# A change to a kernel

A Trainium2 kernel in Tile for eight cores. Each change is traced through the code before it is run; then its result is given, and at the end why.

## The inputs

From the reference program:

~~~python
kernel_name = 'mk_flamingo_gated_d1_seqx_r8_1554b9'
~~~

The reference program's inputs, by name, type and shape, before any split over the cores:

~~~text
x: bfloat16 [64, 64, 256]
ctx_2048: bfloat16 [64, 64, 256]
g_xattn: bfloat16 [1]
g_ffn: bfloat16 [1]
L0_ffn_w_router: bfloat16 [256, 16]
L0_ffn_w_gate: bfloat16 [16, 256, 128]
L0_ffn_w_up: bfloat16 [16, 256, 128]
L0_ffn_w_down: bfloat16 [16, 128, 256]
L0_ffn_w_sh_gate: bfloat16 [256, 704]
L0_ffn_w_sh_up: bfloat16 [256, 704]
L0_ffn_w_sh_down: bfloat16 [704, 256]
L0_ffn_w_sh_expert_gate: bfloat16 [256, 1]
~~~

## The kernel

This version passes the check below.

~~~python
import numpy as np
import ml_dtypes
from concourse import mybir
from concourse.libnrt import (
    PhysicalAddress,
    get_dma_mask_from_physical,
)
BF = mybir.dt.bfloat16
F32 = mybir.dt.float32
ACTF = mybir.ActivationFunctionType
ALU = mybir.AluOpType
AX = mybir.AxisListType
ENG = mybir.EngineType
NT = 4
NH = 2
ORDER = """
bn1 kt0 bn0 kt1 ag1 ag0 sm0 kT0@v kT1@a eps0 bn2 km0@a pw1_0 sm2 bn3 sm1 ag2 ag3 eps1
kt2 ap1_0 pw1_1 ap1_1 qt0 kT2@v km1@a qT0@v V3 qt1 ap1_3 ss0 qT1@v ap1_2 V0 kt3 mxa0 qt2
km2@g tgx mxb0 ss1 kT3@a qT2@a qt3 mxa1 nt0 tm0 tgf nm0@a tt0 mxb1 ts0 km3@g ss2 qT3@v
ex0 tm1 mxa2 tt1 nt1 av0 mxb2 nm1@a ts1 rc0 V2 sm3 mu0 ex1 ss3 tm2 V1 mxa3 tt2 du3_1
ad0@g mxb3 nt2 av1 nm2@a b2_0 nt3 ts2 rc1 g2_0 nm3@a e2_0 tm3 mu1 ex2 pw0 tt3 ts3 ad1@g
du2_1 l2_0 ex3 ht0 av2 b2_1 hc0@v g2_1 rc2 tbl av3 e2_1 mu2 gu0_2 pw1 rc3 ad2@g l2_1 mu3
ht1 gu0_0 si0_2 b2_2 ad3@g hc1@a g2_2 a1_0_2 gu0_10 si0_0 e2_2 b2_3 pw2 g2_3 lo1 gu0_4
a1_0_0 si0_10 lc1@v l2_2 a1_0_10 lo0 gu0_8 si0_4 lc0@v a1_0_4 R0_5 gu0_6 si0_8 R0_16
R0_1 e2_3 R0_3 pw3 R0_2 R0_4 a1_0_8 ht2 gu0_7 si0_6 R0_6@v l2_3 hc2@a R0_7 R0_8 lo2
a1_0_6 ht3 gu0_3 si0_7 R0_9 lc2@a hc3@v R0_10 a1_0_7 lo3 gu1_2 si0_3 R0_11 lc3@v R0_12
R1_1 R1_5 R1_16 R0_13 R1_2 gu1_3 a1_0_3 si1_2 R1_6@g R0_14@v a1_1_2 gu1_9 si1_3 R0_15
R1_3 a1_1_3 R1_4 gu1_1 si1_9 R1_8 R0_17 R1_9 R1_7 R1_10 a1_1_9 cp0 gu1_0 si1_1 R1_11
ct0@v R1_12 a1_1_1 gu1_6 si1_0 R1_13 R1_14@v R1_15 gu1_7 a1_1_0 si1_6 R1_17 a1_1_6 cp1
accA gu0_1 si1_7 ct1@v a1_1_7 gu0_5 si0_1 a1_0_1 gu1_8 si0_5 a1_0_5 gu1_10 si1_8
a2_0_0@v a2_0_1@v gu0_9 si1_10 a1_1_8 a2_0_4@g a1_1_10 dn0_1 si0_9 gu1_4 a2_0_2@v
a2_0_3@g a1_0_9 a2_0_8@v dn0_2 si1_4 a2_0_7@g a2_0_6@v dn0_3 a2_0_5@v a2_0_10@v dn0_5
a1_1_4 a2_1_2@g dn0_4 a2_1_3@v dn0_8 a2_0_9@v a2_1_4@g a2_1_1@v dn0_10 a2_1_7@v dn0_9
a2_1_9@v a2_1_8@v a2_1_10@g dn0_6 a2_1_0@v dn0_7 dn0_0 a2_1_6@g gu1_5 finA accB0 dn1_0_7
si1_5 dn1_0_2 dn1_0_4 dn1_0_0 a1_1_5 dn1_0_1 dn1_0_9 a2_1_5@v dn1_0_8 dn1_0_3 dn1_0_5
dn1_0_10 dn1_0_6 accB1a dn1_a_7 dn1_a_9 finB0 dn1_a_3 dn1_a_0 dn1_a_4 dn1_a_1 dn1_a_8
dn1_a_5 dn1_a_10 dn1_a_6 dn1_a_2 accB1b dn1_b_5 dn1_b_2 finB1a dn1_b_0 dn1_b_8 dn1_b_9
dn1_b_1 dn1_b_4 dn1_b_6 dn1_b_10 dn1_b_3 dn1_b_7 finB1b
"""
def input_shard_spec():
    b = ("core_a", "core_b", "hbm")
    return {"x": (b, None, None), "ctx_2048": (b, None, None)}
def _consts():
    c = np.zeros((128, 404), np.float32)
    c[:, 0:128] = np.eye(128)
    c[:, 128:256] = 200.0 * np.eye(128)
    p = np.arange(128)
    q = p % 64
    k = np.arange(64)
    c[:, 256:320] = np.where(k[None, :] > q[:, None], -200.0, 0.0)
    for j in range(4):
        c[:, 320 + j] = ((p % 64) // 16 == j).astype(np.float32)
    c[:, 324:340] = np.arange(16)[None, :]
    c[:, 340:404] = np.where(q[:, None] > k[None, :], -200.0, 0.0)
    return c.astype(ml_dtypes.bfloat16)
def _selectors():
    c = np.zeros((128, 8, 64), np.float32)
    for r in range(2):
        c[64 * r + np.arange(8), np.arange(8), :] = 1.0
    return c.reshape(128, 512).astype(ml_dtypes.bfloat16)
def kernel(tc, ins, outs):
    nc = tc.nc
    ins = {k: v[tuple(slice(None) for _ in v.shape)] for k, v in ins.items()}
    out = outs[0][:, :, :]
    x = ins["x"].flatten_outer_dims()
    ctx = ins["ctx_2048"].flatten_outer_dims()
    consts = nc.inline_tensor(_consts(), name="attn_consts")
    selectors = nc.inline_tensor(_selectors(), name="attn_selectors")
    from contextlib import ExitStack
    with ExitStack() as es:
        cp = es.enter_context(tc.sbuf_pool(name="const", bufs=1))
        wp = es.enter_context(tc.sbuf_pool(name="work", bufs=4))
        ap_ = es.enter_context(tc.sbuf_pool(name="act", bufs=6))
        a1p = es.enter_context(tc.sbuf_pool(name="act1", bufs=22))
        a2p = es.enter_context(tc.sbuf_pool(name="act2", bufs=22))
        ps_sc = es.enter_context(tc.psum_pool(name="ps_sc", bufs=3))
        ps_w = es.enter_context(tc.psum_pool(name="ps_w", bufs=2))
        land = cp.tile([128, 8, NT, 256], BF, name="land")
        cc = es.enter_context(
            tc.collective(
                replica_groups=[list(range(8))], shared_outs=[land[:]], sems=3
            )
        )
        xt = cp.tile([128, NT, 256], BF, name="xt")
        kt_in = cp.tile([128, NT, 256], BF, name="kt_in")
        cst = cp.tile([128, 404], BF, name="cst")
        xv = x.rearrange("(t p) d -> p t d", p=128)
        cv = ctx.rearrange("(t p) d -> p t d", p=128)
        nc.scalar.dma_start(out=cst[:], in_=consts[:, :])
        nc.sync.dma_start(out=xt[:, 0:2, :], in_=xv[:, 0:2, :])
        nc.sync.dma_start(out=kt_in[:, 0:2, :], in_=cv[:, 0:2, :])
        nc.sync.dma_start(out=xt[:, 2:4, :], in_=xv[:, 2:4, :])
        nc.sync.dma_start(out=kt_in[:, 2:4, :], in_=cv[:, 2:4, :])
        vraw = cp.tile([128, 8, 256], BF, name="vraw")
        cb_v = ctx.rearrange("(b k) d -> k b d", k=64)
        for d in range(2):
            nc.sync.dma_start(out=vraw[64 * d : 64 * d + 64, :, :], in_=cb_v)
        sel = cp.tile([128, 8, 64], BF, name="sel")
        nc.scalar.dma_start(out=sel[:].rearrange("p a k -> p (a k)"), in_=selectors[:, :])
        gx = cp.tile([128, 1], BF, name="gx")
        gf = cp.tile([128, 1], BF, name="gf")
        nc.sync.dma_start(out=gx[:], in_=ins["g_xattn"].unsqueeze(0).to_broadcast([128, 1]))
        nc.sync.dma_start(out=gf[:], in_=ins["g_ffn"].unsqueeze(0).to_broadcast([128, 1]))
        wr = cp.tile([128, 2, 17], BF, name="wr")
        nc.sync.dma_start(
            out=wr[:, :, 0:16],
            in_=ins["L0_ffn_w_router"].rearrange("(p k) e -> p k e", k=2),
        )
        nc.sync.dma_start(
            out=wr[:, :, 16:17],
            in_=ins["L0_ffn_w_sh_expert_gate"].rearrange("(p k) e -> p k e", k=2),
        )
        wg = cp.tile([128, 16, 2, 128], BF, name="wg")
        wu = cp.tile([128, 16, 2, 128], BF, name="wu")
        wd = cp.tile([128, 16, 256], BF, name="wd")
        wsg = cp.tile([128, 2, 640], BF, name="wsg")
        wsu = cp.tile([128, 2, 640], BF, name="wsu")
        wsx = cp.tile([128, 2, 2, 64], BF, name="wsx")
        wsd = cp.tile([128, 6, 256], BF, name="wsd")
        gv = ins["L0_ffn_w_gate"].rearrange("e (p k) f -> p e k f", k=2)
        uv = ins["L0_ffn_w_up"].rearrange("e (p k) f -> p e k f", k=2)
        dv = ins["L0_ffn_w_down"].rearrange("e f h -> f e h")
        wsdv = ins["L0_ffn_w_sh_down"]
        for c in range(4):
            s = slice(4 * c, 4 * c + 4)
            nc.sync.dma_start(out=wg[:, s], in_=gv[:, s])
            nc.sync.dma_start(out=wu[:, s], in_=uv[:, s])
        for i, (dst, src) in enumerate(
            ((wsg, ins["L0_ffn_w_sh_gate"]), (wsu, ins["L0_ffn_w_sh_up"]))
        ):
            nc.sync.dma_start(
                out=dst[:], in_=src.rearrange("(p k) f -> p k f", k=2)[:, :, 0:640]
            )
            nc.sync.dma_start(
                out=wsx[:, :, i], in_=src.rearrange("(p k) f -> p k f", k=2)[:, :, 640:704]
            )
        for c in range(2):
            s = slice(8 * c, 8 * c + 8)
            nc.sync.dma_start(out=wd[:, s], in_=dv[:, s])
        nc.sync.dma_start(
            out=wsd[:, 0:5, :], in_=wsdv[0:640, :].rearrange("(t p) h -> p t h", p=128)
        )
        nc.sync.dma_start(out=wsd[64:128, 5, :], in_=wsdv[640:704, :])
        ident = cst[:, 0:128]
        ident200 = cst[:, 128:256]
        maskneg = cst[:, 256:320]
        masknegT = cst[:, 340:404]
        zz = cp.tile([128, 512], BF, name="zz")
        nc.vector.memset(zz[:], 0.0)
        mhalf = cp.tile([128, 2], F32, name="mhalf")
        nc.vector.memset(mhalf[:], -0.5)
        warm = cp.tile([128, 2], F32, name="warm")
        nc.scalar.activation(warm[:], mhalf[:], ACTF.Exp)
        vd = cp.tile([128, 8, 8, 2, 17], BF, name="vd")
        nc.gpsimd.memset(vd[:], 0.0)
        for d in range(2):
            ps = slice(64 * d, 64 * d + 64)
            nc.gpsimd.memset(vd[ps, :, :, d, 16:17], 1.0)
        a2t = [cp.tile([128, 2, 256], BF, name=f"a2t{h}") for h in range(NH)]
        for h in range(NH):
            nc.vector.memset(a2t[h][0:64, 1, :], 0.0)
        nc.vector.memset(wsd[0:64, 5, :], 0.0)
        hm32 = cp.tile([128, 4], F32, name="hm32")
        nc.vector.tensor_copy(hm32[:], cst[:, 320:324])
        iota = cp.tile([128, 16], F32, name="iota")
        nc.gpsimd.tensor_copy(iota[:], cst[:, 324:340])
        tgx = cp.tile([128, 1], F32, name="tgx")
        tgf = cp.tile([128, 1], F32, name="tgf")
        x1 = cp.tile([128, NT, 256], F32, name="x1")
        hT = cp.tile([128, NH, 2, 256], BF, name="hT")
        lg = cp.tile([128, NT, 17], F32, name="lg")
        nmxs = [cp.tile([128, 2, 64], BF, name=f"nmx{t}") for t in range(NT)]
        for t in range(NT):
            nc.vector.memset(nmxs[t][:], 0.0)
        cb = [cp.tile([128, 17, 256], BF, name=f"cb{h}") for h in range(NH)]
        V, P, A = nc.vector, nc.gpsimd, nc.scalar
        step = {}
        T = {}
        def on(*names):
            def reg(f):
                for n in names:
                    step[n] = f
                return f
            return reg
        def copy(eng, dst, src):
            if eng is A:
                A.copy(dst, src)
            else:
                eng.tensor_copy(dst, src)
        def attention(t):
            h, i = t // 2, t % 2
            qsl = [slice(0, 64), slice(64, 128)]
            @on(f"bn{t}")
            def _(e):
                if ("st", h) not in T:
                    T["st", h] = wp.tile([128, 2, 6], F32, name="sta")
                    T["mv", h] = wp.tile([128, 2, 2], F32, name="mva")
                    T["rs", h] = wp.tile([128, 2], F32, name="rsa")
                V.bn_stats(T["st", h][:, i], xt[:, t, :])
            @on(f"ag{t}")
            def _(e):
                V.bn_aggr(T["mv", h][:, i], T["st", h][:, i])
            if i == 1:
                @on(f"eps{h}")
                def _(e):
                    V.tensor_scalar(T["rs", h][:], T["mv", h][:, :, 1], 1e-5, None, ALU.add)
                @on(f"pw1_{h}")
                def _(e):
                    P.tensor_tensor(T["rs", h][:], T["rs", h][:], mhalf[:], ALU.pow)
            @on(f"kt{t}")
            def _(e):
                T["kps", t] = ps_w.tile([128, 2, 128], BF, name="kps", tag="w")
                for g in range(2):
                    nc.tensor.transpose(
                        T["kps", t][:, g, :], kt_in[:, t, 128 * g : 128 * g + 128], ident
                    )
            @on(f"kT{t}")
            def _(e):
                T["kT", t] = wp.tile([128, 2, 128], BF, name="kT")
                copy(e, T["kT", t][:], T["kps", t][:])
            @on(f"nb1_{t}")
            def _(e):
                T["nb", t] = wp.tile([128, 1], F32, name="nba")
                V.scalar_tensor_tensor(
                    T["nb", t][:],
                    T["mv", h][:, i, 0:1],
                    -1.0,
                    T["rs", h][:, i : i + 1],
                    ALU.mult,
                    ALU.mult,
                )
            @on(f"nb2_{t}")
            def _(e):
                T["nb2", t] = wp.tile([128, 1], F32, name="nbb")
                V.scalar_tensor_tensor(
                    T["nb2", t][:],
                    T["mv2", t][:, 0:1],
                    -1.0,
                    T["rs2", t][:],
                    ALU.mult,
                    ALU.mult,
                )
            @on(f"km{t}")
            def _(e):
                kT = T["kT", t]
                km = T["km", t] = wp.tile([128, 4, 2, 128], BF, name="km")
                if e is V:
                    for j in range(4):
                        V.tensor_scalar(km[:, j], kT[:], hm32[:, j : j + 1], None, ALU.mult)
                elif e is A:
                    for j in range(4):
                        A.activation(
                            km[:, j], kT[:], ACTF.Identity, scale=hm32[:, j : j + 1]
                        )
                else:
                    e.tensor_tensor(
                        km[:].rearrange("p j g k -> p j (g k)"),
                        kT[:]
                        .rearrange("p g k -> p (g k)")
                        .unsqueeze(1)
                        .to_broadcast([128, 4, 256]),
                        cst[:, 320:324].unsqueeze(2).to_broadcast([128, 4, 256]),
                        ALU.mult,
                    )
            @on(f"ap1_{t}")
            def _(e):
                mv, rs = T["mv", h], T["rs", h]
                T["hn", t] = wp.tile([128, 256], BF, name="hn")
                if ("nb", t) in T:
                    A.activation(
                        T["hn", t][:],
                        xt[:, t, :],
                        ACTF.Identity,
                        bias=T["nb", t][:, 0:1],
                        scale=rs[:, i : i + 1],
                    )
                    return
                V.tensor_scalar(
                    T["hn", t][:],
                    xt[:, t, :],
                    mv[:, i, 0:1],
                    rs[:, i : i + 1],
                    ALU.subtract,
                    ALU.mult,
                )
            @on(f"qt{t}")
            def _(e):
                T["qps", t] = ps_w.tile([128, 2, 128], BF, name="qps", tag="w")
                for g in range(2):
                    nc.tensor.transpose(
                        T["qps", t][:, g, :], T["hn", t][:, 128 * g : 128 * g + 128], ident
                    )
            @on(f"qT{t}")
            def _(e):
                T["qT", t] = wp.tile([128, 2, 128], BF, name="qT")
                copy(e, T["qT", t][:], T["qps", t][:])
            def mask(dst, m):
                for c in qsl:
                    for r in range(2):
                        nc.tensor.matmul(
                            dst[c, r],
                            ident200[qsl[r], qsl[r]],
                            m[qsl[r]].unsqueeze(1).to_broadcast([64, 8, 64]),
                            start=True,
                            stop=True,
                            skip_group_check=True,
                        )
            @on(f"sm{t}")
            def _(e):
                T["sc", t] = ps_sc.tile([128, 2, 2, 4, 64], F32, name="sc", tag="sc")
                mask(T["sc", t][:].rearrange("p r a b k -> p r (a b) k"), maskneg)
            @on(f"ss{t}")
            def _(e):
                km, qT, sc = T["km", t], T["qT", t], T["sc", t]
                for g in range(2):
                    for b in range(2):
                        for r in range(2):
                            nc.tensor.matmul(
                                sc[qsl[b], r, g],
                                qT[qsl[r], g, qsl[b]],
                                km[qsl[r], :, g, qsl[b]],
                                start=False,
                                stop=True,
                                skip_group_check=True,
                            )
            def row_max(r):
                V.tensor_reduce(
                    nmxs[t][:, r, 0:8],
                    T["sc", t][:, r].rearrange("p a b k -> p (a b) k"),
                    AX.X,
                    ALU.max,
                    negate=True,
                )
            on(f"mxa{t}")(lambda e: row_max(0))
            on(f"mxb{t}")(lambda e: row_max(1))
            @on(f"nt{t}")
            def _(e):
                T["nps", t] = ps_w.tile([128, 128], BF, name="nps", tag="w")
                nc.tensor.transpose(
                    T["nps", t][:], nmxs[t][:].rearrange("p r a -> p (r a)"), ident
                )
            @on(f"nm{t}")
            def _(e):
                T["nmT", t] = wp.tile([128, 128], BF, name="nmT")
                copy(e, T["nmT", t][:], T["nps", t][:])
            @on(f"tm{t}")
            def _(e):
                T["sct", t] = ps_sc.tile([128, 2, 2, 2, 2, 64], F32, name="sct", tag="sc")
                mask(T["sct", t][:].rearrange("p r g j b q -> p r (g j b) q"), masknegT)
            @on(f"tt{t}")
            def _(e):
                km, qT, sct = T["km", t], T["qT", t], T["sct", t]
                for g in range(2):
                    for b in range(2):
                        for jp in range(2):
                            for d in range(2):
                                for r in range(2):
                                    nc.tensor.matmul(
                                        sct[qsl[d], r, g, jp, b],
                                        km[qsl[r], 2 * jp + d, g, qsl[b]],
                                        qT[qsl[r], g, qsl[b]],
                                        start=False,
                                        stop=True,
                                        skip_group_check=True,
                                    )
            @on(f"ts{t}")
            def _(e):
                nmT, sct = T["nmT", t], T["sct", t]
                for g in range(2):
                    for jp in range(2):
                        for d in range(2):
                            for r in range(2):
                                nc.tensor.matmul(
                                    sct[qsl[d], r, g, jp].rearrange("p b q -> p (b q)"),
                                    sel[qsl[r], 4 * g + 2 * jp + d, :],
                                    nmT[qsl[r], :],
                                    start=False,
                                    stop=True,
                                    skip_group_check=True,
                                )
            @on(f"ex{t}")
            def _(e):
                T["pT", t] = wp.tile([128, 2, 2, 2, 128], BF, name="pT")
                A.activation(
                    T["pT", t][:].rearrange("p r g j q -> p (r g j q)"),
                    T["sct", t][:].rearrange("p r g j b q -> p (r g j b q)"),
                    ACTF.Exp,
                    scale=0.25,
                )
            @on(f"V{t}")
            def _(e):
                bs = slice(2 * t, 2 * t + 2)
                for d in range(2):
                    P.tensor_copy(
                        vd[qsl[d], bs, :, d, 0:16],
                        vraw[qsl[d], bs, :].rearrange(
                            "p b (m d e) -> p b m d e", d=2, e=16
                        )[:, :, :, d, :],
                    )
            @on(f"av{t}")
            def _(e):
                pT = T["pT", t]
                av = T["av", t] = ps_w.tile([128, 16, 17], F32, name="av", tag="w")
                for r in range(2):
                    for g in range(2):
                        for jp in range(2):
                            m = 4 * g + 2 * r + jp
                            for b in range(2):
                                nc.tensor.matmul(
                                    av[qsl[b], 2 * m : 2 * m + 2, :].rearrange(
                                        "p a e -> p (a e)"
                                    ),
                                    pT[:, r, g, jp, qsl[b]],
                                    vd[:, 2 * t + b, m].rearrange("p a e -> p (a e)"),
                                    start=True,
                                    stop=True,
                                )
            @on(f"rc{t}")
            def _(e):
                T["rsum", t] = wp.tile([128, 16], F32, name="rsum")
                V.reciprocal(T["rsum", t][:], T["av", t][:, :, 16])
            @on(f"mu{t}")
            def _(e):
                V.scalar_tensor_tensor(
                    x1[:, t].rearrange("p (h e) -> p h e", e=16),
                    T["av", t][:, :, 0:16],
                    tgx[:, 0:1],
                    T["rsum", t][:].unsqueeze(2).to_broadcast([128, 16, 16]),
                    ALU.mult,
                    ALU.mult,
                )
            @on(f"ad{t}")
            def _(e):
                e.tensor_tensor(x1[:, t], x1[:, t], xt[:, t], ALU.add)
            @on(f"b2_{t}")
            def _(e):
                T["st2", t] = wp.tile([128, 6], F32, name="stb")
                V.bn_stats(T["st2", t][:], x1[:, t])
            @on(f"g2_{t}")
            def _(e):
                T["mv2", t] = wp.tile([128, 2], F32, name="mvb")
                V.bn_aggr(T["mv2", t][:], T["st2", t][:])
            @on(f"e2_{t}")
            def _(e):
                T["rs2", t] = wp.tile([128, 1], F32, name="rsb")
                V.tensor_scalar(T["rs2", t][:], T["mv2", t][:, 1:2], 1e-5, None, ALU.add)
            @on(f"pw{t}")
            def _(e):
                P.tensor_tensor(T["rs2", t][:], T["rs2", t][:], mhalf[:, 0:1], ALU.pow)
            @on(f"l2_{t}")
            def _(e):
                T["h2", t] = wp.tile([128, 256], BF, name="h2")
                if ("nb2", t) in T:
                    A.activation(
                        T["h2", t][:],
                        x1[:, t],
                        ACTF.Identity,
                        bias=T["nb2", t][:, 0:1],
                        scale=T["rs2", t][:, 0:1],
                    )
                    return
                V.tensor_scalar(
                    T["h2", t][:],
                    x1[:, t],
                    T["mv2", t][:, 0:1],
                    T["rs2", t][:, 0:1],
                    ALU.subtract,
                    ALU.mult,
                )
            @on(f"ht{t}")
            def _(e):
                T["hps", t] = ps_w.tile([128, 2, 128], BF, name="hps", tag="w")
                h2v = T["h2", t][:].rearrange("p (c k) -> p k c", k=2)
                for k in range(2):
                    nc.tensor.transpose(T["hps", t][:, k, :], h2v[:, k, :], ident)
            tsl = slice(128 * i, 128 * i + 128)
            @on(f"hc{t}")
            def _(e):
                copy(e, hT[:, h, :, tsl], T["hps", t][:])
            @on(f"lo{t}")
            def _(e):
                T["lps", t] = ps_w.tile([128, 17], F32, name="lps", tag="w")
                for k in range(2):
                    nc.tensor.matmul(
                        T["lps", t][:],
                        hT[:, h, k, tsl],
                        wr[:, k, :],
                        start=(k == 0),
                        stop=(k == 1),
                    )
            @on(f"lc{t}")
            def _(e):
                copy(e, lg[:, t], T["lps", t][:])
        @on("du1_", "du2_", "du3_", "du4_")
        def _(e):
            dm = ps_w.tile([128, 512], F32, name="dm", tag="w")
            nc.tensor.matmul(dm[:], zz[:, 0:128], zz[:], start=True, stop=True)
        on("tgx")(lambda e: A.activation(tgx[:], gx[:], ACTF.Tanh))
        on("tbl")(lambda e: A.activation(warm[:, 0:1], mhalf[:, 0:1], ACTF.Silu))
        on("tgf")(lambda e: A.activation(tgf[:], gf[:], ACTF.Tanh))
        def routing(h):
            m8 = cp.tile([128, 2, 8], F32, name=f"m8{h}")
            i8 = cp.tile([128, 2, 8], mybir.dt.uint32, name=f"i8{h}")
            i4 = cp.tile([128, 2, 4], F32, name=f"i4{h}")
            w4 = cp.tile([128, 2, 4], F32, name=f"w4{h}")
            wn = cp.tile([128, 2, 4], F32, name=f"wn{h}")
            s4 = cp.tile([128, 2], F32, name=f"s4{h}")
            sg_ = cp.tile([128, 2, 1], F32, name=f"sg{h}")
            oh = cp.tile([128, 2, 4, 16], F32, name=f"oh{h}")
            cmb = cp.tile([128, 2, 128], BF, name=f"cmb{h}")
            V.memset(cmb[:], 0.0)
            cm = cp.tile([128, 2, 16], F32, name=f"cm{h}")
            cT = cp.tile([17, 256], BF, name=f"cT{h}")
            ls = slice(2 * h, 2 * h + 2)
            def max8(e):
                for i in range(2):
                    V.max(m8[:, i], lg[:, 2 * h + i, 0:16])
            def idx8(e):
                for i in range(2):
                    V.max_index(i8[:, i], m8[:, i], lg[:, 2 * h + i, 0:16])
            steps = [
                max8,
                idx8,
                lambda e: V.tensor_tensor(
                    w4[:],
                    m8[:, :, 0:4],
                    m8[:, :, 0:1].to_broadcast([128, 2, 4]),
                    ALU.subtract,
                ),
                lambda e: A.activation(w4[:], w4[:], ACTF.Tanh, scale=0.5),
                lambda e: A.activation(sg_[:], lg[:, ls, 16:17], ACTF.Tanh, scale=0.5),
                lambda e: e.tensor_copy(i4[:], i8[:, :, 0:4]),
                lambda e: V.tensor_tensor(
                    oh[:],
                    iota[:].unsqueeze(1).unsqueeze(1).to_broadcast([128, 2, 4, 16]),
                    i4[:].unsqueeze(3).to_broadcast([128, 2, 4, 16]),
                    ALU.is_equal,
                ),
                lambda e: V.tensor_scalar(wn[:], w4[:], -1.0, 1.0, ALU.mult, ALU.add),
                lambda e: V.reciprocal(wn[:], wn[:]),
                lambda e: V.scalar_tensor_tensor(
                    w4[:], w4[:], 1.0, wn[:], ALU.add, ALU.mult
                ),
                lambda e: V.tensor_reduce(s4[:], w4[:], AX.X, ALU.add),
                lambda e: V.reciprocal(s4[:], s4[:]),
                lambda e: V.tensor_tensor(
                    w4[:], w4[:], s4[:].unsqueeze(2).to_broadcast([128, 2, 4]), ALU.mult
                ),
                lambda e: e.tensor_tensor(
                    oh[:],
                    oh[:],
                    w4[:].unsqueeze(3).to_broadcast([128, 2, 4, 16]),
                    ALU.mult,
                ),
                lambda e: V.tensor_reduce(
                    cm[:], oh[:].rearrange("p i f e -> p i e f"), AX.X, ALU.add
                ),
                lambda e: V.tensor_scalar(
                    cmb[:, :, 16:17], sg_[:], 0.5, 0.5, ALU.mult, ALU.add
                ),
                lambda e: V.tensor_copy(cmb[:, :, 0:16], cm[:]),
            ]
            for n, f in enumerate(steps):
                on(f"R{h}_{n + 1}")(f)
            @on(f"cp{h}")
            def _(e):
                T["cps", h] = ps_w.tile([128, 2, 128], BF, name="cps", tag="w")
                for i in range(2):
                    nc.tensor.transpose(T["cps", h][:, i, :], cmb[:, i, :], ident)
            @on(f"ct{h}")
            def _(e):
                copy(e, cT[:], T["cps", h][0:17].rearrange("p i q -> p (i q)"))
                cd = nc.dram_tensor(f"comb_dram{h}", [17, 256], BF)
                nc.sync.dma_start(out=cd[:, :], in_=cT[:])
                for e0, e1 in ((0, 4), (4, 10), (10, 17)):
                    nc.sync.dma_start(
                        out=cb[h][:, e0:e1].rearrange("p e q -> p (e q)"),
                        in_=cd[e0:e1, :]
                        .rearrange("e q -> (e q)")
                        .partition_broadcast(128),
                    )
        ob = cp.tile([128, NT, 256], BF, name="ob")
        outv = out.flatten_outer_dims().rearrange("(r t p) d -> p r t d", r=8, p=128)
        groups = []
        for ep in range(8):
            groups.append([(wg[:, e], wu[:, e], wd[:, e, :], e) for e in (2 * ep, 2 * ep + 1)])
        for sp in range(3):
            grp = []
            for s in range(2 * sp, min(2 * sp + 2, 5)):
                fs = slice(128 * s, 128 * s + 128)
                grp.append((wsg[:, :, fs], wsu[:, :, fs], wsd[:, s, :], 16))
            groups.append(grp)
        NG = len(groups)
        EARLY = 4
        def ffn(h, gi):
            grp = groups[gi]
            if h == 0 and gi < EARLY:
                grp = groups[gi - gi % 2] + groups[gi - gi % 2 + 1]
            early = h == 0 and gi < EARLY
            nb, nt = len(grp), 128 if early else 256
            tail = int(nb == 1)
            up = slice(64, 128)
            tok = slice(128 * (gi % 2), 128 * (gi % 2) + 128) if early else slice(0, 256)
            @on(f"gu{h}_{gi}")
            def _(e):
                gu = T["gu", h, gi] = ps_sc.tile(
                    [128, 2 + tail, nb, nt], F32, name="gu", tag="sc"
                )
                if tail:
                    for k in range(2):
                        nc.tensor.matmul(
                            gu[:, 2, 0],
                            wsx[:, k].rearrange("p w f -> p (w f)"),
                            hT[:, h, k, tok],
                            start=(k == 0),
                            stop=(k == 1),
                        )
                for w in range(2):
                    for i in range(nb):
                        for k in range(2):
                            nc.tensor.matmul(
                                gu[:, w, i],
                                grp[i][w][:, k, :],
                                hT[:, h, k, tok],
                                start=(k == 0),
                                stop=(k == 1),
                            )
            @on(f"si{h}_{gi}")
            def _(e):
                T["sg", h, gi] = ap_.tile([128, nb + tail, nt], BF, name="sg")
                sg, gu = T["sg", h, gi], T["gu", h, gi]
                A.activation(sg[:, 0:nb], gu[:, 0], ACTF.Silu)
                if tail:
                    A.activation(sg[up, 1], gu[0:64, 2, 0], ACTF.Silu)
            @on(f"a1_{h}_{gi}")
            def _(e):
                T["a1", h, gi] = a1p.tile([128, nb + tail, nt], BF, name="a1")
                a1, sg, gu = T["a1", h, gi], T["sg", h, gi], T["gu", h, gi]
                V.tensor_tensor(a1[:, 0:nb], gu[:, 1], sg[:, 0:nb], ALU.mult)
                if tail:
                    V.tensor_tensor(a1[up, 1], gu[up, 2, 0], sg[up, 1], ALU.mult)
            @on(f"a2_{h}_{gi}")
            def _(e):
                T["a2", h, gi] = (
                    a2t[h] if tail else a2p.tile([128, nb, nt], BF, name="a2")
                )
                a1, a2, e0 = T["a1", h, gi], T["a2", h, gi], grp[0][3]
                if e0 == 16:
                    c_ = cb[h][:, 16:17, tok].to_broadcast([128, nb, nt])
                else:
                    c_ = cb[h][:, e0 : e0 + nb, tok]
                e.tensor_tensor(a2[:, 0:nb], a1[:, 0:nb], c_, ALU.mult)
                if tail:
                    e.tensor_tensor(a2[up, 1], a1[up, 1], cb[h][up, 16], ALU.mult)
            def down(acc, qs, cols=slice(0, 256)):
                left[acc] -= 1
                for i in range(nb + tail):
                    for n, q in enumerate(qs):
                        nc.tensor.matmul(
                            T[acc][:, gi % 2 if early else n, :],
                            T["a2", h, gi][:, i, 128 * q : 128 * q + 128],
                            (wsd[:, 5, :] if i == nb else grp[i][2])[:, cols],
                            start=(left[acc] == NG - 1 and i == 0 and n == 0),
                            stop=(left[acc] == 0 and i == nb + tail - 1),
                            skip_group_check=True,
                        )
            if h == 0:
                on(f"dn0_{gi}")(lambda e: down("accA", (0,) if early else (0, 1)))
            else:
                on(f"dn1_0_{gi}")(lambda e: down("accB0", (0,)))
                on(f"dn1_a_{gi}")(lambda e: down("accB1a", (1,), slice(0, 128)))
                on(f"dn1_b_{gi}")(lambda e: down("accB1b", (1,), slice(128, 256)))
        left = {}
        def accumulator(acc, t0, n, c0=0, c1=256):
            left[acc] = NG
            @on(acc)
            def _(e):
                T[acc] = ps_w.tile([128, n, c1 - c0], F32, name=acc, tag="w")
            @on("fin" + acc[3:])
            def _(e):
                V.scalar_tensor_tensor(
                    ob[:, t0 : t0 + n, c0:c1],
                    T[acc][:],
                    tgf[:, 0:1],
                    x1[:, t0 : t0 + n, c0:c1],
                    ALU.mult,
                    ALU.add,
                )
        for t in range(NT):
            attention(t)
        for h in range(NH):
            routing(h)
            for gi in range(NG):
                ffn(h, gi)
        accumulator("accA", 0, 2)
        accumulator("accB0", 2, 1)
        accumulator("accB1a", 3, 1, 0, 128)
        accumulator("accB1b", 3, 1, 128, 256)
        def send(idx, t0, n, c0=0, c1=256, store=True):
            ts = slice(t0, t0 + n)
            for arm in tc.SwitchCoreId([ENG.Pool, ENG.SP]):
                rank = arm.logical % 8
                base = arm.logical - rank
                if rank != 0:
                    ph = logical_to_phys(base, arm.node_id_4)
                    pa = PhysicalAddress.from_phys(ph, node_id=arm.node_id_4)
                    cc.remote_dma(
                        land[:, rank, ts, c0:c1],
                        ob[:, ts, c0:c1],
                        remote_sem=cc.sems[idx],
                        pid=pa.pnc,
                        routing_id=pa.rid,
                        dma_engine_mask=get_dma_mask_from_physical(arm.pa.phys, ph),
                    )
                elif store:
                    if idx == 0:
                        cc.wait_entry_barrier(synchronizes=[land[:]])
                    total = 0
                    for r in range(1, 8):
                        ps = logical_to_phys(base + r, arm.node_id_4)
                        total += bin(
                            get_dma_mask_from_physical(ps, arm.pa.phys)
                        ).count("1")
                    if c0:
                        total *= 2
                    nc.sync.dma_start(out=outv[:, 0, ts, :], in_=ob[:, ts, :])
                    cc.wait_inc(cc.sems[idx], total, acquire=[land[:, :, ts, :]])
                    for t in range(t0, t0 + n):
                        nc.sync.dma_start(
                            out=outv[:, 1:8, t, :], in_=land[:, 1:8, t, :]
                        )
        engines = {"a": A, "v": V, "g": P}
        with tc.manual_schedule(
            engines={ENG.PE, ENG.Activation, ENG.DVE, ENG.Pool}
        ):
            dm = ps_w.tile([128, 512], F32, name="dm", tag="w")
            for _ in range(6):
                nc.tensor.matmul(dm[:], zz[:, 0:128], zz[:], start=True, stop=True)
            for word in ORDER.split():
                name, _, eng = word.partition("@")
                step[name.rstrip("0123456789") if name[:2] == "du" else name](
                    engines.get(eng)
                )
        send(0, 0, 2)
        send(1, 2, 1)
        send(2, 3, 1, 0, 128, store=False)
        send(2, 3, 1, 128, 256)
def logical_to_phys(lg, node):
    from concourse.libnrt import logical_to_physical_core_id
    return logical_to_physical_core_id(lg, node, trn_type="TRN2")
~~~

## The check

Each version is built for the chip and then run in the instruction-level simulator with its race detector on. The run must end, and the outputs must be finite and agree with the reference within bounds. A version can fail by a data race, a semaphore race, a deadlock, NaN or inf, wrong values, a read of memory that it has not written, or a refusal by the build. The simulator fills memory that was never written with NaN and refuses most reads of bytes that still belong to an earlier tile. Tile gives a tile its slot at its first write; tiles of one tag take their slots in the order in which the code first writes them, while other ready work may be reordered; a deadlock over slots is found when the kernel is built.

## Change 1, to the kernel above

~~~diff
--- before.py
+++ after.py
@@ -14,28 +14,28 @@
 NT = 4
 NH = 2
 ORDER = """
-bn1 kt0 bn0 kt1 ag1 ag0 sm0 kT0@v kT1@a eps0 bn2 km0@a pw1_0 sm2 bn3 sm1 ag2 ag3 eps1
-kt2 ap1_0 pw1_1 ap1_1 qt0 kT2@v km1@a qT0@v V3 qt1 ap1_3 ss0 qT1@v ap1_2 V0 kt3 mxa0 qt2
-km2@g tgx mxb0 ss1 kT3@a qT2@a qt3 mxa1 nt0 tm0 tgf nm0@a tt0 mxb1 ts0 km3@g ss2 qT3@v
-ex0 tm1 mxa2 tt1 nt1 av0 mxb2 nm1@a ts1 rc0 V2 sm3 mu0 ex1 ss3 tm2 V1 mxa3 tt2 du3_1
-ad0@g mxb3 nt2 av1 nm2@a b2_0 nt3 ts2 rc1 g2_0 nm3@a e2_0 tm3 mu1 ex2 pw0 tt3 ts3 ad1@g
-du2_1 l2_0 ex3 ht0 av2 b2_1 hc0@v g2_1 rc2 tbl av3 e2_1 mu2 gu0_2 pw1 rc3 ad2@g l2_1 mu3
-ht1 gu0_0 si0_2 b2_2 ad3@g hc1@a g2_2 a1_0_2 gu0_10 si0_0 e2_2 b2_3 pw2 g2_3 lo1 gu0_4
-a1_0_0 si0_10 lc1@v l2_2 a1_0_10 lo0 gu0_8 si0_4 lc0@v a1_0_4 R0_5 gu0_6 si0_8 R0_16
-R0_1 e2_3 R0_3 pw3 R0_2 R0_4 a1_0_8 ht2 gu0_7 si0_6 R0_6@v l2_3 hc2@a R0_7 R0_8 lo2
-a1_0_6 ht3 gu0_3 si0_7 R0_9 lc2@a hc3@v R0_10 a1_0_7 lo3 gu1_2 si0_3 R0_11 lc3@v R0_12
-R1_1 R1_5 R1_16 R0_13 R1_2 gu1_3 a1_0_3 si1_2 R1_6@g R0_14@v a1_1_2 gu1_9 si1_3 R0_15
-R1_3 a1_1_3 R1_4 gu1_1 si1_9 R1_8 R0_17 R1_9 R1_7 R1_10 a1_1_9 cp0 gu1_0 si1_1 R1_11
-ct0@v R1_12 a1_1_1 gu1_6 si1_0 R1_13 R1_14@v R1_15 gu1_7 a1_1_0 si1_6 R1_17 a1_1_6 cp1
-accA gu0_1 si1_7 ct1@v a1_1_7 gu0_5 si0_1 a1_0_1 gu1_8 si0_5 a1_0_5 gu1_10 si1_8
-a2_0_0@v a2_0_1@v gu0_9 si1_10 a1_1_8 a2_0_4@g a1_1_10 dn0_1 si0_9 gu1_4 a2_0_2@v
-a2_0_3@g a1_0_9 a2_0_8@v dn0_2 si1_4 a2_0_7@g a2_0_6@v dn0_3 a2_0_5@v a2_0_10@v dn0_5
-a1_1_4 a2_1_2@g dn0_4 a2_1_3@v dn0_8 a2_0_9@v a2_1_4@g a2_1_1@v dn0_10 a2_1_7@v dn0_9
-a2_1_9@v a2_1_8@v a2_1_10@g dn0_6 a2_1_0@v dn0_7 dn0_0 a2_1_6@g gu1_5 finA accB0 dn1_0_7
-si1_5 dn1_0_2 dn1_0_4 dn1_0_0 a1_1_5 dn1_0_1 dn1_0_9 a2_1_5@v dn1_0_8 dn1_0_3 dn1_0_5
-dn1_0_10 dn1_0_6 accB1a dn1_a_7 dn1_a_9 finB0 dn1_a_3 dn1_a_0 dn1_a_4 dn1_a_1 dn1_a_8
-dn1_a_5 dn1_a_10 dn1_a_6 dn1_a_2 accB1b dn1_b_5 dn1_b_2 finB1a dn1_b_0 dn1_b_8 dn1_b_9
-dn1_b_1 dn1_b_4 dn1_b_6 dn1_b_10 dn1_b_3 dn1_b_7 finB1b
+bn1 kt0 bn0 tm0 ag1 kT0@a ag0 eps0 bn2 km0@a kt1 pw1_0 bn3 kt2 sm1 kT1@v ap1_0 km1@g ag2
+kT2@v qt0 ap1_1 du1_2 km2@a qT0@v sm0 ag3 ss0 eps1 qt1 tt0 mxa0 pw1_1 du1_0 mxb0 qT1@a
+kt3 tgx V0 kT3@a ss1 ap1_2 nt0 ap1_3 qt2 sm2 mxa1 V1 nm0@a qT2@a ts0 tgf mxb1 qt3 km3@g
+ex0 ss2 qT3@v tm1 mxa2 tt1 nt1 av0 mxb2 nm1@a sm3 V3 rc0 ts1 mu0 ss3 V2 ex1 nt2 du2_1
+mxb3 tm2 ad0@g mxa3 tt2 nm2@a av1 b2_0 nt3 ts2 rc1 g2_0 nm3@a e2_0 tm3 mu1 ex2 pw0 tt3
+ts3 ad1@g du3_3 l2_0 ex3 du3_2 ht0 b2_1 av2 hc0@v g2_1 av3 tbl e2_1 rc2 pw1 gu0_2 mu2
+l2_1 ad2@g rc3 ht1 mu3 gu0_0 si0_2 b2_2 ad3@g hc1@a a1_0_2 gu0_6 si0_0 g2_2 b2_3 e2_2
+a1_0_0 pw2 gu0_5 si0_6 g2_3 l2_2 a1_0_6 lo1 lo0 gu0_3 si0_5 lc0@v lc1@v e2_3 R0_1 R0_5
+pw3 a1_0_5 gu0_8 si0_3 R0_3 l2_3 R0_4 R0_2 R0_8 a1_0_3 ht3 gu0_9 si0_8 R0_6@v R0_9 hc3@a
+R0_7 R0_10 a1_0_8 lo3 gu0_10 lc3@a si0_9 R0_11 R0_16 R0_12 gu0_4 R0_13 si0_10 a1_0_9
+R0_14@g R0_15 a1_0_10 gu0_7 si0_4 R0_17 a1_0_4 cp0 ht2 si0_7 gu0_1 hc2@a a1_0_7 ct0@a
+lo2 gu1_6 si0_1 lc2@v R1_1 R1_5 R1_3 R1_16 a1_0_1 R1_4 gu1_0 si1_6 R1_8 R1_2 R1_9 a1_1_6
+R1_6@g gu1_9 si1_0 R1_10 R1_7 R1_11 a1_1_0 gu1_5 si1_9 R1_12 R1_13 R1_14@g a1_1_9 gu1_2
+si1_5 R1_15 R1_17 a1_1_5 cp1 gu1_10 si1_2 ct1@v a2_0_1@v a2_0_0@g gu1_4 a1_1_2 si1_10
+a2_0_2@v a2_0_3@g gu1_7 a1_1_10 si1_4 a1_1_4 a2_0_4@g gu1_3 si1_7 a2_0_10@v a2_0_7@v
+a2_0_6@g gu1_1 a1_1_7 si1_3 a2_0_8@v gu1_8 a1_1_3 a2_0_9@g si1_1 a1_1_1 accA dn0_3
+a2_0_5@g si1_8 a2_1_0@v dn0_7 a2_1_1@v dn0_1 a1_1_8 dn0_10 a2_1_4@g a2_1_3@v a2_1_2@v
+dn0_2 dn0_6 a2_1_6@v a2_1_9@g dn0_9 a2_1_5@v a2_1_10@v dn0_8 a2_1_8@g dn0_4 dn0_5
+a2_1_7@g dn0_0 accB0 dn1_0_3 finA dn1_0_8 dn1_0_1 dn1_0_10 dn1_0_0 dn1_0_7 dn1_0_9
+dn1_0_5 dn1_0_6 dn1_0_2 dn1_0_4 accB1a dn1_a_8 dn1_a_10 finB0 dn1_a_2 dn1_a_5 dn1_a_0
+dn1_a_4 dn1_a_9 dn1_a_6 dn1_a_7 accB1b dn1_b_10 dn1_b_7 dn1_b_0 dn1_b_5 dn1_b_4 dn1_b_9
+dn1_b_2 dn1_a_1 dn1_b_3 dn1_a_3 dn1_b_8 dn1_b_6 finB1a dn1_b_1 finB1b
 """
 def input_shard_spec():
     b = ("core_a", "core_b", "hbm")
@@ -48,8 +48,8 @@
     q = p % 64
     k = np.arange(64)
     c[:, 256:320] = np.where(k[None, :] > q[:, None], -200.0, 0.0)
-    for j in range(4):
-        c[:, 320 + j] = ((p % 64) // 16 == j).astype(np.float32)
+    for j in range(2):
+        c[:, 320 + j] = ((p % 32) // 16 == j).astype(np.float32)
     c[:, 324:340] = np.arange(16)[None, :]
     c[:, 340:404] = np.where(q[:, None] > k[None, :], -200.0, 0.0)
     return c.astype(ml_dtypes.bfloat16)
@@ -160,10 +160,8 @@
         for h in range(NH):
             nc.vector.memset(a2t[h][0:64, 1, :], 0.0)
         nc.vector.memset(wsd[0:64, 5, :], 0.0)
-        hm32 = cp.tile([128, 4], F32, name="hm32")
-        nc.vector.tensor_copy(hm32[:], cst[:, 320:324])
+        hm32 = cp.tile([128, 2], F32, name="hm32")
         iota = cp.tile([128, 16], F32, name="iota")
-        nc.gpsimd.tensor_copy(iota[:], cst[:, 324:340])
         tgx = cp.tile([128, 1], F32, name="tgx")
         tgf = cp.tile([128, 1], F32, name="tgf")
         x1 = cp.tile([128, NT, 256], F32, name="x1")
@@ -243,12 +241,12 @@
             @on(f"km{t}")
             def _(e):
                 kT = T["kT", t]
-                km = T["km", t] = wp.tile([128, 4, 2, 128], BF, name="km")
+                km = T["km", t] = wp.tile([128, 2, 2, 128], BF, name="km")
                 if e is V:
-                    for j in range(4):
+                    for j in range(2):
                         V.tensor_scalar(km[:, j], kT[:], hm32[:, j : j + 1], None, ALU.mult)
                 elif e is A:
-                    for j in range(4):
+                    for j in range(2):
                         A.activation(
                             km[:, j], kT[:], ACTF.Identity, scale=hm32[:, j : j + 1]
                         )
@@ -258,8 +256,8 @@
                         kT[:]
                         .rearrange("p g k -> p (g k)")
                         .unsqueeze(1)
-                        .to_broadcast([128, 4, 256]),
-                        cst[:, 320:324].unsqueeze(2).to_broadcast([128, 4, 256]),
+                        .to_broadcast([128, 2, 256]),
+                        cst[:, 320:322].unsqueeze(2).to_broadcast([128, 2, 256]),
                         ALU.mult,
                     )
             @on(f"ap1_{t}")
@@ -313,16 +311,18 @@
             def _(e):
                 km, qT, sc = T["km", t], T["qT", t], T["sc", t]
                 for g in range(2):
-                    for b in range(2):
-                        for r in range(2):
-                            nc.tensor.matmul(
-                                sc[qsl[b], r, g],
-                                qT[qsl[r], g, qsl[b]],
-                                km[qsl[r], :, g, qsl[b]],
-                                start=False,
-                                stop=True,
-                                skip_group_check=True,
-                            )
+                    for u in range(2):
+                        for b in range(2):
+                            for r in range(2):
+                                rows = slice(64 * r + 32 * u, 64 * r + 32 * u + 32)
+                                nc.tensor.matmul(
+                                    sc[qsl[b], r, g, 2 * u : 2 * u + 2],
+                                    qT[rows, g, qsl[b]],
+                                    km[rows, :, g, qsl[b]],
+                                    start=False,
+                                    stop=True,
+                                    skip_group_check=True,
+                                )
             def row_max(r):
                 V.tensor_reduce(
                     nmxs[t][:, r, 0:8],
@@ -355,10 +355,11 @@
                         for jp in range(2):
                             for d in range(2):
                                 for r in range(2):
+                                    rows = slice(64 * r + 32 * jp, 64 * r + 32 * jp + 32)
                                     nc.tensor.matmul(
                                         sct[qsl[d], r, g, jp, b],
-                                        km[qsl[r], 2 * jp + d, g, qsl[b]],
-                                        qT[qsl[r], g, qsl[b]],
+                                        km[rows, d, g, qsl[b]],
+                                        qT[rows, g, qsl[b]],
                                         start=False,
                                         stop=True,
                                         skip_group_check=True,
@@ -729,6 +730,8 @@
                         nc.sync.dma_start(
                             out=outv[:, 1:8, t, :], in_=land[:, 1:8, t, :]
                         )
+        nc.vector.tensor_copy(hm32[:], cst[:, 320:322])
+        nc.gpsimd.tensor_copy(iota[:], cst[:, 324:340])
         engines = {"a": A, "v": V, "g": P}
         with tc.manual_schedule(
             engines={ENG.PE, ENG.Activation, ENG.DVE, ENG.Pool}
~~~

### Trace

1. The diff, hunk by hunk.
   - `ORDER` is a new sequence of the step names. It moves first writes under tags "sc" (`ps_sc`, 3 slots) and "w" (`ps_w`, 2 slots).
   - `_consts` columns 320:322 now hold `(p % 32) // 16 == j`.
   - `hm32` becomes [128, 2]. Its fill and the `iota` fill move to just before the manual schedule.
   - `km` becomes [128, 2, 2, 128], with two trips or a broadcast to [128, 2, 256].
   - `ss` adds a loop over `u`, contracts 32 rows, and writes `sc[qsl[b], r, g, 2u:2u+2]`.
   - `tt` contracts rows 64r+32jp..+32 and writes the same `sct` places as before.

2. Mask values. In a 64-row half, head j = 2u+d holds rows 16j..16j+15. For u=1, d=0 these are rows 32..47, and (p%32)//16 = 0 there, so column 0 is 1. Contracting rows 32..63 with `km[:, 0]` leaves head 2 alone. `sc[..., 2:4]` receives heads 2 and 3, and `tt` takes d with jp as u. The index `4 * g + 2 * jp + d` in `sel` still agrees, so the arithmetic is right.

3. Shapes. `km[rows, :, g, qsl[b]]` is [32, 2, 64] and the output is [64, 2, 64], so 128 columns each. Rows start at 0, 32, 64 and 96, and outputs at partitions 0 and 64. The Trainium skill (TensorE) lists 0/32/64/96 as tile positions. The GpSimd form uses `cst[:, 320:322]` against [128, 2, 256] and fits. Operands are legal.

4. Are `hm32` and `iota` written before use? `nc.vector.tensor_copy(hm32[:], cst[:, 320:322])` is traced before the first word of `ORDER`, and `km0@a` comes later. `iota` is first read by `R0_7`. Both reads are covered by a tracked dependency on the earlier write.

5. Names and data order in `ORDER`.
   - First trips: `bn1 bn0 ag1 ag0 eps0 pw1_0 ap1_0 qt0 qT0` is in order. `kT0@a` precedes `km0@a`, and `ss0` follows `sm0`, `qT0`, `km0`. `mxa0 mxb0` precede `nt0`, then `nm0`, `ts0`, `ex0`.
   - Middle: `av2` and `av3` follow `V2` and `V3`. `gu0_2` needs only token half 0, after `hc0`. `gu0_6` follows `hc1`. `R0_1` follows `lc0` and `lc1`, and `cp0` follows `R0_17` and `R0_16`. `gu1_6` follows `hc3` and `hc2`.
   - Last: each of `accA`, `accB0`, `accB1a` and `accB1b` has 11 `dn` steps before its `fin`. All 22 `a2` words carry an engine. This closes.

6. Tag "w". After the dummies come `kt0`, `kt1`, `kt2`; `kT0` has released one by then. `qt0 du1_2 qt1` follow `qT0`. `av2` follows the dummies, `av3` follows `hc0`, and `ht1` follows `mu2`. `cp1` follows `ct0`. `accB1a` follows `finA`, and `accB1b` follows `finB0`. Each claim has a release earlier in the order.

7. Tag "sc". `tm0`, `sm1`, `sm0` fill three slots, and the fourth is `sm2`. Does it wait for `ex0`, which needs `ts0` behind `sm2` on TensorE? Slots come from a free pool, and `sc0` is finished by `mxa0` and `mxb0`, both ahead of `sm2`. That slot is free, so no cycle follows. `tm1` follows `mxb1`, `sm3` follows `ex0`, `tm2` follows `mxb2`, and `tm3` follows `mxb3` and `mxa3`. At `gu0_4` the live tiles are `gu0_9` and `gu0_10`, with `a1_0_8` done. At `gu1_4` the live ones are `gu1_2` and `gu1_10`. Closed.

8. Accumulation bits. `mask` starts each bank and half with full 512-column writes, so later matmuls with `start=False` add. `accA` starts with `dn0_3` in half 1, and half 0 is then overwritten with clear bits. `accB1a` and `accB1b` interleave but are separate tiles, so separate banks. Closed.

9. Banks under the new row tiles. `sc` is 2·2·4·64·4 = 4096 bytes, with `r` outermost, so bank r is fixed by `r`. Before the change every writer of bank r (`mask`, `ss`, `tt`, `ts`) contracted rows `qsl[r]`, so one row tile fed each bank. Trips for g=0 now:
   - u0 b0 r0: rows 0..31, bank 0, partitions 0..63.
   - u0 b0 r1: rows 64..95, bank 1.
   - u0 b1 r0: rows 0..31, bank 0, partitions 64..127.
   - u0 b1 r1: rows 64..95, bank 1.
   - u1 b0 r0: rows 32..63, bank 0, partitions 0..63.
   - Last, g1 u1 b1 r1: rows 96..127, bank 1, partitions 64..127.
   Rows 0..31 and 32..63 are two row tiles writing one bank and the same quadrants.

10. Does anything order the first and fifth of those? They differ in columns (0:2 against 2:4), but collision is by bank and quadrant, not address. Both are TensorE, so only queue order stands between them. The Trainium skill (TensorE) says matmuls in distinct row groups run concurrently, starting about 4 ns apart and completing in order. Three matmuls lie between them, none with a wait. The Trainium skill (PSUM) says different row tiles may not access one bank at the same time, that software must order them, and that this raises a collision at four or more fp32 columns. Here there are 128 columns.

11. Does `tt` do the same? For g=0, b=0, jp=0 the rows are 0..31 and 64..95. For jp=1 they are 32..63 and 96..127, into `sct[qsl[d], r, ...]`, with 64 columns and no wait. Bank r again has two row tiles, met at jp 0 to 1 four matmuls apart. `ts` then contracts 64 rows into the same bank.

12. Weighing. Values, names, slots and moved fills close. The remaining fault is two TensorE row tiles writing one PSUM bank and quadrant with nothing but queue order, first in `ss0`. It recurs in every `ss` and `tt`. What stays uncertain is whether the detector treats in-order TensorE writes as a conflict. The forecast is a PSUM bank conflict, reported as a race.

Verdict before the run: it fails with a data race (chance of passing: 40 in 100).

### Result

The version failed with a data race.

~~~text
concourse.bass_interp.WorkerRaceCondition: Worker process crashed during simulation: 1 (exit code 1), 2 (exit code 1), 3 (exit code 1), 4 (exit code 1), 5 (exit code 1), 6 (exit code 1), 7 (exit code 1), 8 (exit code 1)
Worker 1 raised bass_rust.PsumBankConflict: PSUM bank conflict (core 0): PE WRITE(sc_289) and the earlier PE WRITE(sc_289) both use PSUM bank 2, partitions 0-31, and nothing orders them: the earlier instruction is PE instruction #56 and engine PE is only synchronized with PE instructions through #44. PSUM collision: two Tensor Engine matmuls from different row tiles (stationary operands at SBUF partitions 0 and 32, tiling mode 32x64) write the same PSUM bank quadrant (partitions 0-63 and 0-63) without ordering. The PE array runs different row tiles of one tiling mode concurrently; on trn2 this [cut]
Prior Instruction I-295 :  PE Matmult wait:S[Activation_88]>=4 out=[dt.float32@sc_289_set:[[1024, 64], [1, 128]]] in=[dt.bfloat16@km_252_set:[[512, 32], [256, 2], [1, 64]], dt.bfloat16@qT_287_set:[[256, 32], [1, 64]]] start_tensor_calc=False stop_tensor_calc=True tile_size=(32, 64) tile_position=(0, 0) ldweights=False  layer=timed_kernel
Current Instruction I-299 :  PE Matmult out=[dt.float32@sc_289_set+128:[[1024, 64], [1, 128]]] in=[dt.bfloat16@km_252_set+16384:[[512, 32], [256, 2], [1, 64]], dt.bfloat16@qT_287_set+8192:[[256, 32], [1, 64]]] start_tensor_calc=False stop_tensor_calc=True tile_size=(32, 64) tile_position=(32, 0) ldweights=False  layer=timed_kernel
Prior Instruction Traceback:
File "kernel.py", line 744, in kernel
step[name.rstrip("0123456789") if name[:2] == "du" else name](
File "kernel.py", line 318, in _
nc.tensor.matmul(
~~~

## Trying a fix

Step 10 found this fault. The message's I-295 and I-299 are its first and fifth `ss0` matmuls: `sc_289`, bank 2, SBUF partitions 0 and 32, mode 32x64. PE is synchronized through #44, the earlier write is #56. A wait or an explicit drain can separate the row tiles; six PSUM banks in `ps_sc` and two in `ps_w` leave no spare banks. `tt` needs it too.

~~~diff
--- before.py
+++ after.py
@@ -162,4 +162,5 @@
         nc.vector.memset(wsd[0:64, 5, :], 0.0)
         hm32 = cp.tile([128, 2], F32, name="hm32")
+        seen = cp.tile([128, 16], F32, name="seen")
         iota = cp.tile([128, 16], F32, name="iota")
         tgx = cp.tile([128, 1], F32, name="tgx")
@@ -293,4 +294,6 @@
                 T["qT", t] = wp.tile([128, 2, 128], BF, name="qT")
                 copy(e, T["qT", t][:], T["qps", t][:])
+            def order(src):
+                V.tensor_copy(seen[:], src[:, :, 0])
             def mask(dst, m):
                 for c in qsl:
@@ -311,6 +314,8 @@
             def _(e):
                 km, qT, sc = T["km", t], T["qT", t], T["sc", t]
-                for g in range(2):
-                    for u in range(2):
+                for u in range(2):
+                    if u:
+                        order(sc[:].rearrange("p r a b k -> p (r a b) k"))
+                    for g in range(2):
                         for b in range(2):
                             for r in range(2):
@@ -351,7 +356,9 @@
             def _(e):
                 km, qT, sct = T["km", t], T["qT", t], T["sct", t]
-                for g in range(2):
-                    for b in range(2):
-                        for jp in range(2):
+                for jp in range(2):
+                    if jp:
+                        order(sct[:].rearrange("p r g j b q -> p (r g j b) q"))
+                    for g in range(2):
+                        for b in range(2):
                             for d in range(2):
                                 for r in range(2):
@@ -368,4 +375,5 @@
             def _(e):
                 nmT, sct = T["nmT", t], T["sct", t]
+                order(sct[:].rearrange("p r g j b q -> p (r g j b) q"))
                 for g in range(2):
                     for jp in range(2):
~~~

Each pass now uses one row tile per bank. The VectorE copy into `seen` touches every 64-column block, so it waits for the first pass, and the second pass waits for the copy. `ts` is separated likewise. Every new wait points backwards in program order, so no cycle arises, and `seen` adds 64 bytes per partition. The remaining risk is a conflict between the 64-row mask matmuls and the 32-row ones, or a fault that this one hid. Chance of passing: 80 in 100.

The patched version passed the check.

The run confirms that the patch cures the fault in the simulator; the patched version was not run on a chip. The patch keeps the two-column mask and the 32-row contraction, but gives up queue-only overlap: TensorE waits for VectorE between the passes. The copy in `ts` is more order than needed for t = 0 and 1, where `nm` already follows `nt` and `tt`. For t = 2 and 3 its need is not shown either: the message speaks of row tiles of one tiling mode, `ts` contracts 64 rows where `tt` contracts 32, and the 64-row mask matmuls of `tm2` and the 32-row ones of `tt2` passed with no new wait between them. No run tested it, or the `tt` hunk, alone.

## Why change 1 failed

The deciding rule stands in the Trainium skill's PSUM page: different row tiles may not write one bank at once, and software must order them. Disjoint columns do not help, since bank and quadrant decide. Before the change the contraction over `qsl[r]` protected these lines, because it gave bank `r` one row tile. The hazard is real on a chip too: the skill reports error 1004 at four or more fp32 columns per matmul.

The trace in hindsight. The forecast was right, and steps 9 and 10 hold.

Step 11's distance holds by bank and quadrant: with d and r inside jp, the d = 0, r = 0 matmuls of jp=0 and jp=1 are four apart and both write partitions 0..63. The d = 1, r = 0 matmul of jp=0 is only two before the latter, but it writes partitions 64..127.

Step 6 is false where it says "`qt0 du1_2 qt1` follow `qT0`": in the new `ORDER`, `qt0` and `du1_2` come before `qT0@v`, which reads what `qt0` wrote, and only `qt1` follows it. The slots still close, because `kT1@v` and `kT2@v` release theirs ahead of `qt0`.

The result settles step 12's doubt: the detector does count two TensorE writes from different row tiles as a conflict. The failing run stopped in `ss`, so the `tt` conflict was not shown by a message. In the patched version both loops finish one row tile per bank, have VectorE read the banks, and only then start the other. The moved `hm32` and `iota` fills remain and passed, as step 4 allowed, and so do the 32-row operands and masks of steps 2 and 3.

To carry over. When a matmul contracts fewer than 128 rows, list for each PSUM bank and quadrant the SBUF start partitions of the operands of all matmuls that write it; two different row tiles of one tiling mode with only queue order between them conflict, even on disjoint columns.
